# A change to a kernel

A Trainium2 kernel in Tile for eight cores. Each change is traced through the code before it is run; then its result is given, and at the end why.

## The inputs

From the reference program:

~~~python
kernel_name = 'mk_sandwich_d1_jaxref_r4_c40fd2'
_drawn_inputs = setup_float32
def setup_float32(seed: int=0):
    np.random.seed(seed)
    _w = jnp.asarray
    def _L0_attn_setup():
        import jax, jax.numpy as jnp
        import numpy as np
        D, E, N, D_DELTA, D_CONV = (512, 1024, 16, 128, 4)
        B_SZ, L = (1, 512)
        EPS = 1e-05
        def _silu(x):
            return x * jax.nn.sigmoid(x)
        key = jax.random.key(0)
        ks = jax.random.split(key, 16)
        s = lambda k, shape, scale: jax.random.normal(k, shape, dtype=jnp.float32) * scale
        return {'resid': s(ks[0], (B_SZ, L, D), 1.0), 'norm_w': jnp.ones((D,), jnp.float32), 'W_skip': s(ks[1], (D, E), D ** (-0.5)), 'W_in': s(ks[2], (D, E), D ** (-0.5)), 'conv_w': s(ks[3], (D_CONV, 1, E), D_CONV ** (-0.5)), 'conv_b': s(ks[4], (E,), 0.02), 'W_delta_1': s(ks[5], (E, D_DELTA), E ** (-0.5)), 'W_delta_2': s(ks[6], (D_DELTA, E), D_DELTA ** (-0.5)), 'b_delta_2': s(ks[7], (E,), 0.02), 'W_B': s(ks[8], (E, N), E ** (-0.5)), 'W_C': s(ks[9], (E, N), E ** (-0.5)), 'A_log': s(ks[10], (E, N), 0.5), 'W_D': jnp.ones((E,), jnp.float32), 'W_out': s(ks[11], (E, D), E ** (-0.5))}
    _L0_attn_in = _L0_attn_setup()
    def _L0_ffn_setup():
        import jax, jax.numpy as jnp
        import numpy as np
        TOP_K = 8
        key = jax.random.key(0)
        k1, k2, k3 = jax.random.split(key, 3)
        B, S, H, E = (4, 1024, 512, 64)
        hidden_states = jax.random.normal(k1, (B, S, H), dtype=jnp.float32)
        router_weight = jax.random.normal(k2, (E, H), dtype=jnp.float32)
        router_bias = jnp.zeros((E,), dtype=jnp.float32)
        expert_bias = jax.random.normal(k3, (E, H), dtype=jnp.float32) * 0.1
        return {'hidden_states': hidden_states, 'router_weight': router_weight, 'router_bias': router_bias, 'expert_bias': expert_bias}
    _L0_ffn_in = _L0_ffn_setup()
    _d = {'L0_attn_resid': _L0_attn_in['resid'], 'L0_attn_norm_w': _L0_attn_in['norm_w'], 'L0_attn_W_skip': _L0_attn_in['W_skip'], 'L0_attn_W_in': _L0_attn_in['W_in'], 'L0_attn_conv_w': _L0_attn_in['conv_w'], 'L0_attn_conv_b': _L0_attn_in['conv_b'], 'L0_attn_W_delta_1': _L0_attn_in['W_delta_1'], 'L0_attn_W_delta_2': _L0_attn_in['W_delta_2'], 'L0_attn_b_delta_2': _L0_attn_in['b_delta_2'], 'L0_attn_W_B': _L0_attn_in['W_B'], 'L0_attn_W_C': _L0_attn_in['W_C'], 'L0_attn_A_log': _L0_attn_in['A_log'], 'L0_attn_W_D': _L0_attn_in['W_D'], 'L0_attn_W_out': _L0_attn_in['W_out'], 'L0_ffn_router_weight': _L0_ffn_in['router_weight'], 'L0_ffn_router_bias': _L0_ffn_in['router_bias'], 'L0_ffn_expert_bias': _L0_ffn_in['expert_bias']}
    _x0 = _d['L0_attn_resid']
    _d['L0_attn_resid'] = jax.random.normal(jax.random.fold_in(jax.random.key(0), 1), (2, 2048, 512), dtype=_x0.dtype)
    del _x0
    return _d
def setup_float32(seed=0):
    import zlib
    import numpy as np
    out = dict(_drawn_inputs(seed))
    spreads = {'L0_attn_norm_w': (1.0, 0.2), 'L0_attn_W_D': (1.0, 0.2), 'L0_ffn_router_bias': (0.0, 2.0)}
    factors = {'L0_attn_conv_b': 5.701, 'L0_attn_b_delta_2': 22.238}
    for name, (base, spread) in spreads.items():
        noise = np.random.default_rng([zlib.crc32(name.encode()), seed]).standard_normal(out[name].shape)
        drawn = base * np.exp(spread * noise) if base else spread * noise
        out[name] = jnp.asarray(drawn.astype(out[name].dtype))
    for name, factor in factors.items():
        out[name] = (out[name] * factor).astype(out[name].dtype)
    return out
def setup_inputs():
    return {k: jnp.asarray(v).astype(jnp.bfloat16) for k, v in setup_float32(0).items()}
~~~

## The kernel

This version passes the check below.

~~~python
from contextlib import ExitStack
import numpy as np
import concourse.bass as bass
from concourse import mybir
BF = mybir.dt.bfloat16
F32 = mybir.dt.float32
ACT = mybir.ActivationFunctionType
OP = mybir.AluOpType
AX = mybir.AxisListType
GROUPS = [list(range(8))]
EPS = 1e-5
def input_shard_spec():
    all8 = ("core_a", "core_b", "hbm")
    return {
        "L0_attn_resid": ("core_a", None, None),
        "L0_attn_W_delta_2": (None, all8),
        "L0_attn_b_delta_2": (all8,),
        "L0_attn_A_log": (all8, None),
        "L0_attn_W_D": (all8,),
    }
def kernel(tc, ins, outs):
    nc = tc.nc
    resid = ins["L0_attn_resid"]
    out = outs[0]
    NCH = 4
    with ExitStack() as es:
        cst = es.enter_context(tc.sbuf_pool(name="cst", bufs=1))
        wk = es.enter_context(tc.sbuf_pool(name="wk", bufs=2))
        pg = es.enter_context(tc.psum_pool(name="pg", bufs=1))
        def psum(shape, dt=F32, tag="ps", bufs=2):
            return pg.tile(shape, dt, name=tag, tag=tag, bufs=bufs)
        ones = cst.tile([128, 512], BF, name="ones")
        nc.vector.memset(ones[:], 1.0)
        xh = cst.tile([16, 512], BF, name="xh")
        nc.gpsimd.memset(xh[:], 0.0)
        rows = cst.tile([64, 128], BF, name="rows")
        nc.gpsimd.memset(rows[:], 0.0)
        j = nc.sync.partition_id() % 4
        xa = cst.tile([128, NCH, 512], BF, name="xa")
        rv = resid[0].rearrange("(c r) d -> r c d", c=NCH)
        nc.sync.dma_start(out=xa[:, 0, :], in_=rv[bass.ds(j * 128, 128), 0, :])
        nc.sync.dma_start(out=xh[0:3, :], in_=resid[0, bass.ds(j * 125 + (j // 2) * 3 + (j // 3) * 3, 3), :])
        hv = resid[0, 509 : 509 + 1536, :].rearrange("(c r) d -> r c d", c=3)
        for c in range(3):
            nc.sync.dma_start(out=xh[3 + 3 * c : 6 + 3 * c, :], in_=hv[bass.ds(j * 128, 3), c, :])
        mtab = nc.inline_tensor(np.array([[0.0], [1.0], [1.0], [1.0]], dtype=np.float32), name="halomask")
        mask = cst.tile([128, 1], F32, name="mask")
        nc.sync.dma_start(out=mask[:], in_=mtab[bass.ds(j, 1), :].to_broadcast([128, 1]))
        win = cst.tile([128, 4, 1024], BF, name="win")
        wsk = cst.tile([128, 4, 1024], BF, name="wsk")
        wd1 = cst.tile([128, 8, 128], BF, name="wd1")
        wbc = cst.tile([128, 8, 32], BF, name="wbc")
        wd2 = cst.tile([128, 128], BF, name="wd2")
        alog = cst.tile([128, 16], BF, name="alog")
        wout = cst.tile([128, 8, 512], BF, name="wout")
        rw = cst.tile([64, 512], BF, name="rw")
        rb = cst.tile([128, 64], BF, name="rb")
        eb = cst.tile([64, 512], BF, name="eb")
        cbr = cst.tile([128, 1024], BF, name="cbr")
        nc.vector.memset(cbr[:], 0.0)
        nc.scalar.dma_start(out=rows[0:32, :], in_=ins["L0_attn_conv_w"].rearrange("k o (e p) -> (k o e) p", p=128))
        nc.scalar.dma_start(out=rows[32:36, :], in_=ins["L0_attn_norm_w"].rearrange("(k p) -> k p", p=128))
        for h in range(2):
            nc.scalar.dma_start(out=win[:, 2 * h : 2 * h + 2, :], in_=ins["L0_attn_W_in"].rearrange("(k p) e -> p k e", p=128)[:, 2 * h : 2 * h + 2, :])
        nc.gpsimd.dma_start(out=alog[:], in_=ins["L0_attn_A_log"][:, :])
        nc.gpsimd.dma_start(out=rows[44:45, :], in_=ins["L0_attn_b_delta_2"][None, :])
        nc.gpsimd.dma_start(out=rows[45:46, :], in_=ins["L0_attn_W_D"][None, :])
        nc.sync.dma_start(out=wd1[:], in_=ins["L0_attn_W_delta_1"].rearrange("(k p) e -> p k e", p=128))
        nc.sync.dma_start(out=cbr[0:1, :], in_=ins["L0_attn_conv_b"][None, :])
        nc.sync.dma_start(out=xa[:, 1:NCH, :], in_=rv[bass.ds(j * 128, 128), 1:NCH, :])
        nc.sync.dma_start(out=wbc[:, :, 0:16], in_=ins["L0_attn_W_B"].rearrange("(k p) e -> p k e", p=128))
        nc.sync.dma_start(out=wbc[:, :, 16:32], in_=ins["L0_attn_W_C"].rearrange("(k p) e -> p k e", p=128))
        nc.sync.dma_start(out=wd2[:], in_=ins["L0_attn_W_delta_2"][:, :])
        nc.sync.dma_start(out=wsk[:], in_=ins["L0_attn_W_skip"].rearrange("(k p) e -> p k e", p=128))
        nc.sync.dma_start(out=wout[:], in_=ins["L0_attn_W_out"].rearrange("(k p) e -> p k e", p=128))
        nc.sync.dma_start(out=rw[:], in_=ins["L0_ffn_router_weight"][:, :])
        nc.sync.dma_start(out=rb[:], in_=ins["L0_ffn_router_bias"][None, :].to_broadcast([128, 64]))
        nc.sync.dma_start(out=eb[:], in_=ins["L0_ffn_expert_bias"][:, :])
        ET = mybir.EngineType
        es.enter_context(tc.manual_schedule(engines={ET.PE, ET.Activation, ET.DVE, ET.Pool}))
        def warm(n):
            w = psum([128, 512], tag="tp", bufs=1)
            for _ in range(n):
                nc.tensor.matmul(w[:], ones[:, 0:128], ones[:], start=True, stop=True)
        warm(18)
        ident = cst.tile([128, 128], BF, name="ident")
        nc.gpsimd.affine_select(out=ident[:], in_=ones[:, 0:128], pattern=[[-1, 128]], compare_op=OP.is_equal, fill=0.0, base=0, channel_multiplier=1)
        mhalf = cst.tile([128, 2], F32, name="mhalf")
        nc.vector.memset(mhalf[:], -0.5)
        halves = cst.tile([128, 128], BF, name="halves")
        nc.vector.memset(halves[:], 0.5)
        cols = cst.tile([128, 64], F32, name="cols")
        colsb = cst.tile([128, 64], BF, name="colsb")
        cdiag = cst.tile([128, 33, 128], BF, name="cdiag")
        def columns():
            rp = psum([128, 64], BF)
            nc.tensor.transpose(rp[:], rows[:], ident[0:64, 0:64])
            nc.vector.tensor_copy(cols[:], rp[:])
            nc.vector.tensor_scalar(colsb[:], rp[:], 0.5, None, OP.mult)
        def conv_diags():
            cd = cdiag[:, 0:32, :].rearrange("p (k e) f -> p k e f", k=4)
            cb = colsb[:, 0:32].rearrange("p (k e) -> p k e", k=4)
            for h in range(2):
                nc.gpsimd.affine_select(
                    out=cd[:, :, 4 * h : 4 * h + 4, :], in_=cb[:, :, 4 * h : 4 * h + 4, None].to_broadcast([128, 4, 4, 128]),
                    pattern=[[0, 4], [0, 4], [-1, 128]], compare_op=OP.is_equal, fill=0.0, base=0, channel_multiplier=1)
            nc.gpsimd.affine_select(
                out=cdiag[:, 32, :], in_=cols[:, 45:46].to_broadcast([128, 128]),
                pattern=[[-1, 128]], compare_op=OP.is_equal, fill=0.0, base=0, channel_multiplier=1)
        negA = cst.tile([128, 16], F32, name="negA")
        dummy = cst.tile([128, 2], F32, name="dummy")
        def table(f):
            nc.scalar.activation(dummy[:, 0:1], ones[:, 0:1], f)
        def rsqrt_(dst, src, P):
            nc.gpsimd.tensor_tensor(dst, src, mhalf[:P, 0 : src.shape[1]], OP.pow)
        def stats(src, P, tag):
            st = wk.tile([128, 6], F32, name="st" + tag)
            mv = wk.tile([128, 2], F32, name="mv" + tag, bufs=NCH)
            nc.vector.bn_stats(st[:P], src)
            nc.vector.bn_aggr(mv[:P], st[:P])
            return mv
        def front_norm(src, P, tag):
            mv = stats(src, P, tag)
            t = wk.tile([128, 2], F32, name="t" + tag)
            nc.vector.tensor_scalar(t[:P, 0:1], mv[:P, 1:2], 1.0 + EPS, EPS * EPS, OP.mult, OP.add)
            nc.vector.tensor_scalar(t[:P, 1:2], mv[:P, 1:2], EPS, None, OP.add)
            r = wk.tile([128, 2], F32, name="r" + tag, bufs=NCH)
            rsqrt_(r[:P], t[:P], P)
            yield
            xn = wk.tile([128, 512], BF, name="xn" + tag, bufs=3 if P == 128 else 1)
            nc.vector.tensor_scalar(xn[:P], src, mv[:P, 0:1], r[:P, 0:1], OP.subtract, OP.mult)
            yield xn, mv, r
        xT = cst.tile([128, 4, NCH, 131], BF, name="xT")
        sk = cst.tile([128, 8, NCH, 128], BF, name="sk")
        xl = cst.tile([128, NCH, 512], BF, name="xl")
        xns = {}
        def norm_src(c):
            return (xh[:], 16, "h") if c == "h" else (xa[:, c, :], 128, "f")
        def norm_stats(cs):
            gs = [front_norm(*norm_src(c)) for c in cs]
            for g in gs:
                next(g)
            for c, g in zip(cs, gs):
                xns[c] = next(g)
        def norm_T(c):
            xn, mv, r = xns[c]
            tp = psum([128, 4, 128], BF)
            for k in range(4):
                nc.tensor.transpose(tp[:, k, :], xn[:, k * 128 : k * 128 + 128], ident[:])
            nc.vector.tensor_tensor(xT[:, :, c, 3:131], tp[:], cols[:, 32:36, None].to_broadcast([128, 4, 128]), OP.mult)
        def norm_xl(c):
            xn, mv, r = xns[c]
            nc.vector.tensor_scalar(xl[:, c, :], xa[:, c, :], mv[:, 0:1], r[:, 1:2], OP.subtract, OP.mult)
        def halo_T():
            xnh = xns["h"][0]
            hp = psum([128, 4, 16], BF)
            for k in range(4):
                nc.tensor.transpose(hp[:, k, :], xnh[0:16, k * 128 : k * 128 + 128], ident[0:16, 0:16])
            nc.vector.tensor_tensor(
                xT[:, :, :, 0:3], hp[:, :, 0:12].rearrange("p k (c t) -> p k c t", c=4),
                cols[:, 32:36, None, None].to_broadcast([128, 4, 4, 3]), OP.mult)
            nc.vector.tensor_scalar(xT[:, :, 0, 0:3], xT[:, :, 0, 0:3], mask[:, 0:1], None, OP.mult)
        Xs, Gs = {}, {}
        def XG(c):
            return Xs[c], Gs[c]
        fr = {}
        def front_in(c, g, tag="ps", bufs=2):
            if g == 0:
                fr[c] = wk.tile([128, 8, 131], BF, name="xin", bufs=1)
            xin = fr[c]
            g0 = 3 * g
            gn = min(3, 8 - g0)
            ip = psum([128, 3, 131], tag=tag, bufs=bufs)
            for e in range(gn):
                for k in range(4):
                    nc.tensor.matmul(ip[:, e], win[:, k, (g0 + e) * 128 : (g0 + e) * 128 + 128], xT[:, k, c, :], start=(k == 0), stop=(k == 3))
            yield
            nc.scalar.activation(xin[:, g0 : g0 + gn], ip[:, 0:gn], ACT.Copy)
            yield
        def front_conv(c, g, silu, tag="ps", bufs=2):
            if g == 0:
                fr[c] = (fr[c], wk.tile([128, 8, 128], BF, name="xs", bufs=2))
            xin, xs = fr[c]
            cp = psum([128, 4, 128], tag=tag, bufs=bufs)
            for e in range(4):
                et = 4 * g + e
                nc.tensor.matmul(cp[:, e], cbr[:, et * 128 : et * 128 + 128], halves[:], start=True, stop=False)
                for k in range(4):
                    nc.tensor.matmul(cp[:, e], cdiag[:, k * 8 + et, :], xin[:, et, k : k + 128], start=False, stop=(k == 3))
            yield
            o = xs[:, 4 * g : 4 * g + 4]
            if silu:
                nc.scalar.activation(o, cp[:], ACT.Silu, scale=2.0)
                yield
            else:
                th = wk.tile([128, 4, 128], F32, name="tanh", bufs=1)
                nc.scalar.activation(th[:], cp[:], ACT.Tanh)
                yield True
                nc.vector.scalar_tensor_tensor(o, th[:], 1.0, cp[:], OP.add, OP.mult)
        def front_proj(c, tag="ps", bufs=2):
            xs = fr[c][1]
            G = wk.tile([128, 160], BF, name="G", bufs=2)
            dp = psum([128, 160], tag=tag, bufs=bufs)
            for et in range(8):
                nc.tensor.matmul(dp[:, 0:128], wd1[:, et, :], xs[:, et, :], start=(et == 0), stop=(et == 7))
            for et in range(8):
                nc.tensor.matmul(dp[:, 128:160], xs[:, et, :], wbc[:, et, :], start=(et == 0), stop=(et == 7))
            yield
            nc.scalar.activation(G[:], dp[:], ACT.Copy)
            fr[c] = (xs, G)
            yield
        def exchange(c):
            xs, G = fr[c]
            X = wk.tile([128, 8, 128], BF, name="X", bufs=3)
            GA = wk.tile([128, 8, 160], BF, name="GA", bufs=3)
            with tc.collective(replica_groups=GROUPS, shared_outs=[X[:], GA[:]], sems=2) as cc:
                i1 = cc.remote_dma_broadcast_einops(GA[:], G[:], remote_sem=cc.sems[1], repeat="R P F -> S P R F")
                i0 = cc.remote_dma_broadcast_einops(X[:], xs[:], remote_sem=cc.sems[0], rearrange="R P S F -> S P R F")
                cc.wait_inc(cc.sems[1], i1, acquire=[GA[:]])
                cc.wait_inc(cc.sems[0], i0, acquire=[X[:]])
            Xs[c], Gs[c] = X, GA
        def skip(c, g):
            sp = psum([128, 4, 128])
            for e in range(4):
                et = 4 * g + e
                for k in range(4):
                    nc.tensor.matmul(sp[:, e], wsk[:, k, et * 128 : et * 128 + 128], xT[:, k, c, 3:131], start=(k == 0), stop=(k == 3))
            yield
            th = wk.tile([128, 4, 128], F32, name="tanh", bufs=1)
            nc.scalar.activation(th[:], sp[:], ACT.Tanh, scale=0.5)
            yield True
            nc.vector.scalar_tensor_tensor(sk[:, 4 * g : 4 * g + 4, c, :], th[:], 1.0, sp[:], OP.add, OP.mult)
        pos = ""
        def goto(p, times=1):
            for _ in range(times):
                yield
                while pos != p:
                    yield
        def in_step(*groups):
            for g in groups:
                yield from goto("P")
                next(g)
                dve = next(g)
                if dve:
                    yield from goto("D", 2)
                for _ in g:
                    pass
        def in_pairs(g0, g1):
            yield from goto("P")
            next(g0)
            next(g0)
            yield from goto("P")
            next(g1)
            next(g1)
            yield from goto("D", 2)
            for _ in g0:
                pass
            yield from goto("D")
            for _ in g1:
                pass
        def at_once(*groups):
            for g in groups:
                for _ in g:
                    pass
        KD, KC = 5, 5
        DB, DC = {}, {}
        def diag(q, which):
            c, p = divmod(q, 8)
            _, GA = XG(c)
            D = wk.tile([128, 2, 8, 128], BF, name="D" + "BC"[which], bufs=(KD, KC)[which])
            o = 128 + 16 * which + 2 * p
            for i in range(2):
                nc.gpsimd.affine_select(
                    out=D[:, i], in_=GA[:, :, o + i : o + i + 1].to_broadcast([128, 8, 128]),
                    pattern=[[0, 8], [-1, 128]], compare_op=OP.is_equal, fill=0.0, base=0, channel_multiplier=1)
            (DB, DC)[which][q] = D
        state = cst.tile([128, 16, 2], F32, name="state")
        pre = {}
        late = False
        def scan_pre(c):
            nonlocal late
            X, GA = XG(c)
            d = wk.tile([128, 2, 512], F32, name="d")
            head = c == 0
            if not head:
                yield from goto("P")
            dps = []
            for b in range(2):
                dps.append(psum([128, 4, 128]))
                nc.tensor.matmul(dps[b][:], wd2[:], GA[:, 4 * b : 4 * b + 4, 0:128], start=True, stop=True)
            if not head:
                yield from goto("F")
            for b in range(2):
                nc.scalar.activation(d[:, b, :].rearrange("p (r f) -> p r f", r=4), dps[b][:], ACT.Softplus, bias=cols[:, 44:45])
            late = not head
            dxT = wk.tile([128, 8, 128], BF, name="dxT")
            pre[c] = (d, dxT)
            if head:
                st_a(0)
                st_a(1)
                st_a(2)
            else:
                yield from goto("D")
            dx = wk.tile([128, 8, 128], BF, name="dx", bufs=1)
            eng = nc.vector if head else nc.gpsimd
            for b in range(2):
                eng.tensor_tensor(dx[:, 4 * b : 4 * b + 4], d[:, b, :].rearrange("p (r f) -> p r f", r=4), X[:, 4 * b : 4 * b + 4, :], OP.mult)
            if not head:
                yield from goto("P", 2)
            for b in range(2):
                tp = psum([128, 4, 128], BF)
                for r in range(4):
                    nc.tensor.transpose(tp[:, r, :], dx[:, 4 * b + r, :], ident[:])
                if head:
                    nc.vector.tensor_copy(dxT[:, 4 * b : 4 * b + 4], tp[:])
                else:
                    nc.scalar.activation(dxT[:, 4 * b : 4 * b + 4], tp[:], ACT.Copy)
                if b == 0 and not head:
                    yield from goto("E")
        NS = NCH * 16
        As, Bs, Hs, HTs = {}, {}, {}, {}
        def st_a(s):
            if s >= NS:
                return
            c, n = divmod(s, 16)
            d = pre[c][0]
            a = wk.tile([128, 2, 512], F32, name="a", bufs=4)
            nc.scalar.activation(a[:].rearrange("p b f -> p (b f)"), d[:].rearrange("p b f -> p (b f)"), ACT.Exp, scale=negA[:, n : n + 1])
            As[s] = a
        def st_b(s, b):
            if s >= NS:
                return
            c, n = divmod(s, 16)
            dxT = pre[c][1]
            D = DB[s // 2]
            bp = psum([128, 4, 128], tag="bp", bufs=3)
            for r in range(4):
                nc.tensor.matmul(bp[:, r, :], dxT[:, 4 * b + r, :], D[:, s % 2, 4 * b + r, :], start=True, stop=True)
            Bs[s, b] = bp
        def st_scan(s, b):
            c, n = divmod(s, 16)
            if s % 2 == 0 and b == 0:
                Hs[s // 2] = wk.tile([128, 2, 2, 512], BF, name="h", bufs=3)
            h = Hs[s // 2]
            init = 0.0 if c == 0 else state[:, n, b : b + 1]
            nc.vector.tensor_tensor_scan(h[:, s % 2, b, :], As[s][:, b, :], Bs.pop((s, b))[:].rearrange("p r f -> p (r f)"), init, OP.mult, OP.add)
            if s % 2 == 0 and b == 0 and s:
                carry(s // 2 - 1)
        def carry(q):
            c, p = divmod(q, 8)
            if c + 1 < NCH:
                nc.vector.tensor_copy(state[:, 2 * p : 2 * p + 2, :], Hs[q][:, :, :, 511])
        def st_t(s, bs=(0, 1)):
            h = Hs[s // 2]
            n = len(bs)
            tp = psum([128, 8, 128], BF, tag="tp", bufs=1)
            hT = wk.tile([128, 8, 128], BF, name="hT", bufs=3)
            lo, hi = 4 * bs[0], 4 * bs[-1] + 4
            for r in range(lo, hi):
                nc.tensor.transpose(tp[:, r, :], h[:, s % 2, r // 4, (r % 4) * 128 : (r % 4) * 128 + 128], ident[:])
            yield
            nc.scalar.activation(hT[:, lo:hi], tp[:, lo:hi], ACT.Copy)
            HTs[s] = hT
        yps, Ys = {}, {}
        def st_y(s, bs=(0, 1)):
            if s < 0:
                return
            c, n = divmod(s, 16)
            X, _ = XG(c)
            if n == 0:
                yps[c] = [psum([128, 512], tag=f"yp{b}", bufs=1) for b in range(2)]
                for b in range(2):
                    nc.tensor.matmul(yps[c][b][:].rearrange("p (r f) -> p r f", r=4), cdiag[:, 32, :], X[:, 4 * b : 4 * b + 4, :], start=True, stop=False)
            yp = yps[c]
            hT = HTs.pop(s)
            D = DC[s // 2]
            for r in range(4 * bs[0], 4 * bs[-1] + 4):
                nc.tensor.matmul(yp[r // 4][:, (r % 4) * 128 : (r % 4) * 128 + 128], hT[:, r, :], D[:, s % 2, r, :], start=False, stop=(n == 15 and r % 4 == 3))
        def y_out(c):
            yp = yps[c]
            ysb = wk.tile([128, 8, 128], BF, name="ysb", bufs=1)
            for b in range(2):
                o = ysb[:, 4 * b : 4 * b + 4].rearrange("p r f -> p (r f)")
                if c + 1 < NCH or b == 0:
                    nc.scalar.activation(o, yp[b][:], ACT.Copy, scale=0.5)
                else:
                    nc.vector.tensor_scalar(o, yp[b][:], 0.5, None, OP.mult)
            Y = wk.tile([128, 8, 128], BF, name="Y")
            with tc.collective(replica_groups=GROUPS, shared_outs=[Y[:]], sems=1) as cc:
                inc = cc.remote_dma_broadcast_einops(Y[:], ysb[:], remote_sem=cc.sems[0], rearrange="R P S F -> S P R F")
                cc.wait_inc(cc.sems[0], inc, acquire=[Y[:]])
            Ys[c] = Y
        rwT = cst.tile([128, 4, 64], BF, name="rwT")
        def ffn_weights():
            for i, t in enumerate((rw, eb)):
                yield from goto("P")
                t2 = wk.tile([128, 512], BF, name="x1", bufs=1)
                m = wk.tile([64, 1], F32, name="wm")
                nc.scalar.activation(t2[0:64, :], t[:], ACT.Copy, scale=-1.0 / 512, accum_out=m[:])
                nc.gpsimd.tensor_scalar(t[:], t[:], m[:], None, OP.add)
            yield from goto("P", 3)
            rwp = psum([128, 4, 64], BF)
            for k in range(4):
                nc.tensor.transpose(rwp[:, k, :], rw[:, k * 128 : k * 128 + 128], ident[0:64, 0:64])
            nc.scalar.activation(rwT[:], rwp[:], ACT.Copy)
        def small(name):
            return wk.tile([128, 1], F32, name=name)
        def out_gather(O, halves):
            w = 512 // halves
            with tc.collective(replica_groups=GROUPS, shared_outs=[O], sems=halves) as cc:
                x2 = yield
                incs = []
                for h in range(halves):
                    incs.append(cc.remote_dma_broadcast_einops(
                        O[:, :, h * w : h * w + w], x2[:, h * w : h * w + w], remote_sem=cc.sems[h], repeat="R P F -> S P R F"))
                    if h + 1 < halves:
                        yield
                for h in range(halves):
                    cc.wait_inc(cc.sems[h], incs[h], acquire=[O[:, :, h * w : h * w + w]])
            yield
        def out_store(c, O, hs, engines):
            for cs in hs:
                for b in range(2):
                    engines[b].dma_start(
                        out=out[b, c * 512 : c * 512 + 512, cs].rearrange("(r p) d -> p r d", p=128),
                        in_=O[:, 4 * b : 4 * b + 4, cs])
        def out_all(c, x2):
            O = wk.tile([128, 8, 512], BF, name="O", bufs=1)
            g = out_gather(O[:], 1)
            next(g)
            g.send(x2)
            out_store(c, O[:], [slice(0, 512)], (nc.sync, nc.sync))
        x2s = {}
        epst = cst.tile([128, 1], F32, name="epst")
        nc.gpsimd.memset(epst[:], EPS)
        def rstd(dst, var, name, fast):
            t = small("t" + name)
            if fast:
                nc.scalar.activation(t[:], var, ACT.Sqrt, bias=epst[:])
                nc.vector.reciprocal(dst, t[:])
            else:
                nc.gpsimd.tensor_scalar(t[:], var, EPS, None, OP.add)
                rsqrt_(dst, t[:], 128)
        def back(c):
            last = c == NCH - 1
            halves = [slice(0, 256), slice(256, 512)] if last else [slice(0, 512)]
            if last:
                O = win[:].rearrange("p k (a f) -> p (k a) f", f=512)
                gather = out_gather(O, 2)
                next(gather)
            ys = wk.tile([128, 8, 128], BF, name="ys", bufs=1)
            for h in range(2):
                nc.vector.tensor_tensor(ys[:, 4 * h : 4 * h + 4], Ys[c][:, 4 * h : 4 * h + 4], sk[:, 4 * h : 4 * h + 4, c, :], OP.mult)
            yield "P"
            ops = [psum([128, cs.stop - cs.start]) for cs in halves]
            for op, cs in zip(ops, halves):
                nc.tensor.matmul(op[:], ident[:], xl[:, c, cs], start=True, stop=False)
                for et in range(8):
                    if et == 4 and not last:
                        yield "P"
                    nc.tensor.matmul(op[:], ys[:, et, :], wout[:, et, cs], start=False, stop=(et == 7))
            yield "D"
            yield "D"
            st1 = wk.tile([128, 2, 6], F32, name="st1")
            mv1 = wk.tile([128, 2], F32, name="mv1")
            for h, op in enumerate(ops):
                nc.vector.bn_stats(st1[:, h], op[:])
            nc.vector.bn_aggr(mv1[:], st1[:, 0 : len(halves)])
            r1 = small("r1")
            rstd(r1[:], mv1[:, 1:2], "1", last)
            if last:
                table(ACT.Exp)
            yield "D"
            if c < 2:
                yield "D"
            x1 = wk.tile([128, 512], BF, name="x1", bufs=1)
            for op, cs in zip(ops, halves):
                nc.vector.scalar_tensor_tensor(x1[:, cs], op[:], r1[:], xa[:, c, cs], OP.mult, OP.add)
            mv2 = stats(x1[:], 128, "l2")
            r2 = small("r2")
            rstd(r2[:], mv2[:, 1:2], "2", False)
            f = wk.tile([128, 512], BF, name="f", bufs=1)
            k1 = small("k1")
            x1k = wk.tile([128, 512], F32, name="x1k", bufs=1)
            def side():
                eng = nc.vector if last else nc.gpsimd
                eng.tensor_scalar(f[:], x1[:], mv2[:, 0:1], r2[:], OP.subtract, OP.mult)
                nc.gpsimd.tensor_tensor(k1[:], mv1[:, 0:1], r1[:], OP.mult)
                eng.tensor_scalar(x1k[:], x1[:], k1[:], None, OP.subtract)
            if not last:
                side()
            yield "P"
            tp = psum([128, 4, 128], BF)
            for k in range(4):
                nc.tensor.transpose(tp[:, k, :], x1[:, k * 128 : k * 128 + 128], ident[:])
            x1T = wk.tile([128, 4, 128], BF, name="x1T", bufs=1)
            nc.scalar.activation(x1T[:], tp[:], ACT.Copy)
            yield "E"
            lp = psum([128, 64])
            for k in range(4):
                nc.tensor.matmul(lp[:], x1T[:, k, :], rwT[:, k, :], start=(k == 0), stop=(k == 3))
            yield "D"
            l = wk.tile([128, 64], F32, name="l")
            nc.vector.scalar_tensor_tensor(l[:], lp[:], r2[:], rb[:], OP.mult, OP.add)
            m8 = wk.tile([128, 8], F32, name="m8")
            nc.vector.max(m8[:], l[:])
            nm = small("nm")
            nc.vector.tensor_scalar(nm[:], m8[:, 0:1], -1.0, None, OP.mult)
            rep = wk.tile([128, 64], F32, name="rep")
            nc.vector.match_replace(rep[:], m8[:], l[:], -3.0e38)
            yield "P"
            ex = wk.tile([128, 64], F32, name="ex")
            sm = small("sm")
            nc.scalar.activation(ex[:], l[:], ACT.Exp, bias=nm[:], accum_out=sm[:])
            epsm = small("epsm")
            nc.gpsimd.tensor_scalar(epsm[:], sm[:], sm[:], EPS, OP.mult, OP.mult)
            yield "D"
            yield "D"
            if c < 2:
                yield "D"
            w = wk.tile([128, 64], BF, name="w")
            s8 = small("s8")
            nc.vector.scalar_tensor_tensor(w[:], rep[:], -1.0e38, ex[:], OP.is_lt, OP.mult, accum_out=s8[:])
            if last:
                side()
            yield "P"
            wp = psum([64, 128], BF)
            nc.tensor.transpose(wp[:], w[:], ident[:])
            wT = wk.tile([64, 128], BF, name="wT")
            nc.scalar.activation(wT[:], wp[:], ACT.Copy)
            if last:
                table(ACT.Sqrt)
            yield "E"
            bps = [psum([128, cs.stop - cs.start]) for cs in halves]
            for bp, cs in zip(bps, halves):
                nc.tensor.matmul(bp[:], wT[:], eb[:, cs], start=True, stop=True)
            yield "D"
            o2 = wk.tile([128, 512], F32, name="o2", bufs=1)
            r3 = small("r3")
            t3 = small("t3")
            for bp, cs in zip(bps, halves):
                nc.vector.scalar_tensor_tensor(o2[:, cs], f[:, cs], s8[:], bp[:], OP.mult, OP.add)
            if last:
                sq = wk.tile([128, 4, 128], BF, name="x1T", bufs=1)[:].rearrange("p k f -> p (k f)")
                q = [small("q0"), small("q1")]
                for h, cs in enumerate(halves):
                    nc.scalar.activation(sq[:, cs], o2[:, cs], ACT.Square, accum_out=q[h][:])
                nc.vector.tensor_scalar(t3[:], q[0][:], 1.0 / 512, epsm[:], OP.mult, OP.add)
                sd = small("sd")
                nc.scalar.activation(sd[:], q[1][:], ACT.Sqrt, bias=t3[:], scale=1.0 / 512)
                nc.vector.reciprocal(r3[:], sd[:])
            else:
                mv3 = stats(o2[:], 128, "l3")
                nc.gpsimd.tensor_tensor(t3[:], mv3[:, 1:2], epsm[:], OP.add)
                rsqrt_(r3[:], t3[:], 128)
            yield "D"
            if c < 2:
                yield "D"
            x2 = wk.tile([128, 512], BF, name="x2")
            for h, cs in enumerate(halves):
                nc.vector.scalar_tensor_tensor(x2[:, cs], o2[:, cs], r3[:], x1k[:, cs], OP.mult, OP.add)
                if last:
                    gather.send(x2) if h == 0 else next(gather)
            if last:
                out_store(c, O, halves, (nc.sync, nc.scalar))
            elif c == NCH - 2:
                x2s[c] = x2
            else:
                out_all(c, x2)
        def run(g):
            for _ in g:
                pass
        nc.scalar.activation(negA[:], alog[:], ACT.Exp)
        table(ACT.Silu)
        norm_stats([0, "h"])
        columns()
        norm_T(0)
        warm(5)
        halo_T()
        nc.vector.tensor_scalar(negA[:], negA[:], -1.0, None, OP.mult)
        conv_diags()
        norm_stats([1, 2, 3])
        at_once(*(front_in(0, g, "bp", 3) for g in range(3)))
        at_once(*(front_conv(0, g, True, "bp", 3) for g in range(2)))
        norm_T(1)
        at_once(front_proj(0, "bp", 3))
        table(ACT.Softplus)
        exchange(0)
        at_once(front_in(1, 0))
        for c in range(2, NCH):
            norm_T(c)
        nd, ndc, upto = 0, 0, 8
        def diags(s, most=99):
            nonlocal nd, ndc
            while most:
                most -= 1
                okd = nd < upto and 2 * (nd - KD) + 2 <= s
                okc = ndc < upto and 2 * (ndc - KC) + 4 <= s
                if okd and (nd - 1 <= ndc or not okc):
                    diag(nd, 0)
                    nd += 1
                elif okc:
                    diag(ndc, 1)
                    ndc += 1
                else:
                    return
        diags(0, 4)
        at_once(front_in(1, 1), front_in(1, 2))
        run(scan_pre(0))
        st_b(0, 0)
        st_b(0, 1)
        st_b(1, 0)
        for c in range(NCH):
            norm_xl(c)
        diags(0)
        now = 0
        def until(s):
            while now < s:
                yield
        def front(c):
            nonlocal upto
            pair = in_pairs if c < 3 else in_step
            yield from pair(front_conv(c, 0, False), front_conv(c, 1, False))
            yield from in_step(front_proj(c))
            exchange(c)
            upto = 8 * (c + 1)
        def background():
            yield from front(1)
            yield from in_step(*(front_in(2, g) for g in range(3)))
            yield from scan_pre(1)
            yield from in_pairs(skip(0, 0), skip(0, 1))
            yield from ffn_weights()
            yield from front(2)
            yield from until(21)
            yield from scan_pre(2)
            yield from in_step(skip(1, 0), skip(1, 1))
            yield from in_step(*(front_in(3, g) for g in range(3)))
            yield from front(3)
            yield from until(37)
            yield from scan_pre(3)
            yield from in_step(skip(2, 0), skip(2, 1), skip(3, 0), skip(3, 1))
        def placed(g):
            for p in g:
                yield from goto(p)
        def from_place(p, g):
            while pos != p:
                yield
            yield from g
        active = [background()]
        def hop(p):
            nonlocal pos
            pos = p
            for g in list(active):
                if next(g, StopIteration) is StopIteration:
                    active.remove(g)
        for s in range(NS):
            c, n = divmod(s, 16)
            now = s
            if not late:
                st_a(s + 3)
            st_scan(s, 0)
            st_b(s + 1, 1)
            st_y(s - 2)
            if c and n == 1:
                y_out(c - 1)
            hop("P")
            if s == NS - 1:
                run(st_t(s, (0,)))
            st_scan(s, 1)
            if c >= 1 and n == 3:
                active.append(from_place("D", placed(back(c - 1))))
            hop("D")
            st_b(s + 2, 0)
            if s < NS - 1:
                t = st_t(s)
                next(t)
                hop("E")
                run(t)
                if late:
                    st_a(s + 3)
                    late = False
                hop("F")
            diags(s + 1)
        while active:
            hop("P")
            hop("D")
            hop("E")
            hop("F")
        st_y(NS - 2)
        st_y(NS - 1, (0,))
        run(st_t(NS - 1, (1,)))
        st_y(NS - 1, (1,))
        y_out(NCH - 1)
        table(ACT.Sqrt)
        out_all(NCH - 2, x2s[NCH - 2])
        warm(9)
        run(back(NCH - 1))
~~~

## The check

Each version is built for the chip and then run in the instruction-level simulator with its race detector on. The run must end, and the outputs must be finite and agree with the reference within bounds. A version can fail by a data race, a semaphore race, a deadlock, NaN or inf, wrong values, a read of memory that it has not written, or a refusal by the build. The simulator fills memory that was never written with NaN and refuses most reads of bytes that still belong to an earlier tile. Tile gives a tile its slot at its first write; tiles of one tag take their slots in the order in which the code first writes them, while other ready work may be reordered; a deadlock over slots is found when the kernel is built. The race detector takes semaphore waits and drains, with what follows from them, as order. Queue order serves between TensorE's matmuls and transposes, except in the row-tile case below; on another engine it does not order a compute instruction's write after an earlier compute instruction's read, whatever the distance. It also counts as data races, when nothing orders them, two engines on one PSUM bank and 32-partition quadrant, reads included; two matmuls from different row tiles of one tiling mode into one bank and quadrant; and two Pool instructions in which different Q7 cores both read or both write the same 16 partitions, the cores being counted from each operand's start partition. A wait on an engine's compute instruction covers its earlier compute instructions. Most reads of SBUF or PSUM bytes last written under another tensor's name are refused, padding included.

## Change 1, to the kernel above

~~~diff
--- before.py
+++ after.py
@@ -150,7 +150,7 @@
             nc.vector.tensor_tensor(xT[:, :, c, 3:131], tp[:], cols[:, 32:36, None].to_broadcast([128, 4, 128]), OP.mult)
         def norm_xl(c):
             xn, mv, r = xns[c]
-            nc.vector.tensor_scalar(xl[:, c, :], xa[:, c, :], mv[:, 0:1], r[:, 1:2], OP.subtract, OP.mult)
+            nc.gpsimd.tensor_scalar(xl[:, c, :], xa[:, c, :], mv[:, 0:1], r[:, 1:2], OP.subtract, OP.mult)
         def halo_T():
             xnh = xns["h"][0]
             hp = psum([128, 4, 16], BF)
@@ -236,28 +236,37 @@
                 yield
                 while pos != p:
                     yield
+        held = 0
+        def slots(p, n=1):
+            while held + n > 2:
+                yield from goto(p)
+        def hold(n):
+            nonlocal held
+            held += n
         def in_step(*groups):
             for g in groups:
                 yield from goto("P")
+                yield from slots("P")
                 next(g)
                 dve = next(g)
                 if dve:
+                    hold(1)
                     yield from goto("D", 2)
+                    hold(-1)
                 for _ in g:
                     pass
         def in_pairs(g0, g1):
-            yield from goto("P")
-            next(g0)
-            next(g0)
-            yield from goto("P")
-            next(g1)
-            next(g1)
-            yield from goto("D", 2)
-            for _ in g0:
-                pass
-            yield from goto("D")
-            for _ in g1:
-                pass
+            for g in (g0, g1):
+                yield from goto("P")
+                yield from slots("P")
+                next(g)
+                next(g)
+                hold(1)
+            for g, n in ((g0, 2), (g1, 1)):
+                yield from goto("D", n)
+                for _ in g:
+                    pass
+                hold(-1)
         def at_once(*groups):
             for g in groups:
                 for _ in g:
@@ -277,6 +286,7 @@
         state = cst.tile([128, 16, 2], F32, name="state")
         pre = {}
         late = False
+        active = []
         def scan_pre(c):
             nonlocal late
             X, GA = XG(c)
@@ -284,12 +294,15 @@
             head = c == 0
             if not head:
                 yield from goto("P")
+                yield from slots("P", 2)
+                hold(2)
             dps = []
             for b in range(2):
                 dps.append(psum([128, 4, 128]))
                 nc.tensor.matmul(dps[b][:], wd2[:], GA[:, 4 * b : 4 * b + 4, 0:128], start=True, stop=True)
             if not head:
                 yield from goto("F")
+                hold(-2)
             for b in range(2):
                 nc.scalar.activation(d[:, b, :].rearrange("p (r f) -> p r f", r=4), dps[b][:], ACT.Softplus, bias=cols[:, 44:45])
             late = not head
@@ -300,14 +313,22 @@
                 st_a(1)
                 st_a(2)
             else:
-                yield from goto("D")
+                yield from goto("D", 2 if c == 1 else 1)
             dx = wk.tile([128, 8, 128], BF, name="dx", bufs=1)
-            eng = nc.vector if head else nc.gpsimd
+            eng = nc.vector if c < 2 else nc.gpsimd
             for b in range(2):
                 eng.tensor_tensor(dx[:, 4 * b : 4 * b + 4], d[:, b, :].rearrange("p (r f) -> p r f", r=4), X[:, 4 * b : 4 * b + 4, :], OP.mult)
+            g = scan_pre_T(c, dx, dxT)
+            if head:
+                run(g)
+            else:
+                active.append(g)
+        def scan_pre_T(c, dx, dxT):
+            head = c == 0
             if not head:
-                yield from goto("P", 2)
+                yield from goto("P", 1 if c < 2 else 4)
             for b in range(2):
+                yield from slots("EP"[b == 0])
                 tp = psum([128, 4, 128], BF)
                 for r in range(4):
                     nc.tensor.transpose(tp[:, r, :], dx[:, 4 * b + r, :], ident[:])
@@ -399,6 +420,7 @@
                 nc.scalar.activation(t2[0:64, :], t[:], ACT.Copy, scale=-1.0 / 512, accum_out=m[:])
                 nc.gpsimd.tensor_scalar(t[:], t[:], m[:], None, OP.add)
             yield from goto("P", 3)
+            yield from slots("P")
             rwp = psum([128, 4, 64], BF)
             for k in range(4):
                 nc.tensor.transpose(rwp[:, k, :], rw[:, k * 128 : k * 128 + 128], ident[0:64, 0:64])
@@ -452,6 +474,9 @@
             for h in range(2):
                 nc.vector.tensor_tensor(ys[:, 4 * h : 4 * h + 4], Ys[c][:, 4 * h : 4 * h + 4], sk[:, 4 * h : 4 * h + 4, c, :], OP.mult)
             yield "P"
+            while held > 1:
+                yield "P"
+            hold(1)
             ops = [psum([128, cs.stop - cs.start]) for cs in halves]
             for op, cs in zip(ops, halves):
                 nc.tensor.matmul(op[:], ident[:], xl[:, c, cs], start=True, stop=False)
@@ -476,6 +501,7 @@
             x1 = wk.tile([128, 512], BF, name="x1", bufs=1)
             for op, cs in zip(ops, halves):
                 nc.vector.scalar_tensor_tensor(x1[:, cs], op[:], r1[:], xa[:, c, cs], OP.mult, OP.add)
+            hold(-1)
             mv2 = stats(x1[:], 128, "l2")
             r2 = small("r2")
             rstd(r2[:], mv2[:, 1:2], "2", False)
@@ -490,18 +516,26 @@
             if not last:
                 side()
             yield "P"
+            while held > 1:
+                yield "P"
             tp = psum([128, 4, 128], BF)
             for k in range(4):
                 nc.tensor.transpose(tp[:, k, :], x1[:, k * 128 : k * 128 + 128], ident[:])
             x1T = wk.tile([128, 4, 128], BF, name="x1T", bufs=1)
             nc.scalar.activation(x1T[:], tp[:], ACT.Copy)
             yield "E"
+            while held > 1:
+                yield "E"
+            hold(1)
             lp = psum([128, 64])
             for k in range(4):
                 nc.tensor.matmul(lp[:], x1T[:, k, :], rwT[:, k, :], start=(k == 0), stop=(k == 3))
             yield "D"
+            if c < 2:
+                yield "D"
             l = wk.tile([128, 64], F32, name="l")
             nc.vector.scalar_tensor_tensor(l[:], lp[:], r2[:], rb[:], OP.mult, OP.add)
+            hold(-1)
             m8 = wk.tile([128, 8], F32, name="m8")
             nc.vector.max(m8[:], l[:])
             nm = small("nm")
@@ -518,12 +552,15 @@
             yield "D"
             if c < 2:
                 yield "D"
+                yield "D"
             w = wk.tile([128, 64], BF, name="w")
             s8 = small("s8")
             nc.vector.scalar_tensor_tensor(w[:], rep[:], -1.0e38, ex[:], OP.is_lt, OP.mult, accum_out=s8[:])
             if last:
                 side()
             yield "P"
+            while held > 1:
+                yield "P"
             wp = psum([64, 128], BF)
             nc.tensor.transpose(wp[:], w[:], ident[:])
             wT = wk.tile([64, 128], BF, name="wT")
@@ -531,15 +568,21 @@
             if last:
                 table(ACT.Sqrt)
             yield "E"
+            while held > 1:
+                yield "E"
+            hold(1)
             bps = [psum([128, cs.stop - cs.start]) for cs in halves]
             for bp, cs in zip(bps, halves):
                 nc.tensor.matmul(bp[:], wT[:], eb[:, cs], start=True, stop=True)
             yield "D"
+            if c < 2:
+                yield "D"
             o2 = wk.tile([128, 512], F32, name="o2", bufs=1)
             r3 = small("r3")
             t3 = small("t3")
             for bp, cs in zip(bps, halves):
                 nc.vector.scalar_tensor_tensor(o2[:, cs], f[:, cs], s8[:], bp[:], OP.mult, OP.add)
+            hold(-1)
             if last:
                 sq = wk.tile([128, 4, 128], BF, name="x1T", bufs=1)[:].rearrange("p k f -> p (k f)")
                 q = [small("q0"), small("q1")]
@@ -610,8 +653,6 @@
         st_b(0, 0)
         st_b(0, 1)
         st_b(1, 0)
-        for c in range(NCH):
-            norm_xl(c)
         diags(0)
         now = 0
         def until(s):
@@ -626,10 +667,10 @@
             upto = 8 * (c + 1)
         def background():
             yield from front(1)
-            yield from in_step(*(front_in(2, g) for g in range(3)))
+            yield from in_step(front_in(2, 0))
             yield from scan_pre(1)
+            yield from in_step(front_in(2, 1), front_in(2, 2))
             yield from in_pairs(skip(0, 0), skip(0, 1))
-            yield from ffn_weights()
             yield from front(2)
             yield from until(21)
             yield from scan_pre(2)
@@ -646,7 +687,7 @@
             while pos != p:
                 yield
             yield from g
-        active = [background()]
+        active.append(background())
         def hop(p):
             nonlocal pos
             pos = p
@@ -656,6 +697,10 @@
         for s in range(NS):
             c, n = divmod(s, 16)
             now = s
+            if n == 13:
+                norm_xl(c)
+            if s == 12:
+                active.append(ffn_weights())
             if not late:
                 st_a(s + 3)
             st_scan(s, 0)
~~~

### Trace

1. Hunks in order.
 - `norm_xl`: Vector to Pool, writes `xl`.
 - New counter `held` with `slots`/`hold`; `in_step` and `in_pairs` use it for the two "ps" PSUM slots.
 - `active = []` moves up.
 - `scan_pre`: takes two slots, one more "D" for chunk 1, `dx` on Vector for c < 2, transposes split into `scan_pre_T`, which is appended to `active`.
 - `ffn_weights`: a slot test before `rwp`.
 - `back`: slot tests, holds for `ops`, `lp`, `bps`, extra "D" for c < 2.
 - `norm_xl` calls move from the head to n == 13.
 - `background`: `front_in(2, 0)` before `scan_pre(1)`, the other two after it; `ffn_weights` runs apart from s == 12.

2. Names. `held` and `active` are bound in `kernel` before any generator runs; only `hold` assigns, with `nonlocal`. `run` is defined before `run(scan_pre(0))`. With held = 0 the head's `scan_pre_T` yields nowhere, so both halves of `dxT` are written before `st_b(0, 0)`. `"EP"[b == 0]` gives "P", then "E". All names resolve.

3. Pool `norm_xl`: SBUF bf16 in and out, fp32 [128,1] scalars, no PSUM. The Trainium skill's PSUM page bars GpSimd from PSUM only, and no operand is there. Are `mv` and `r` still alive at n = 13? Tags "mvf" and "rf" have `bufs=NCH` = 4 and exactly four tiles are made, so none is displaced; `back` uses "mvl2", "mvl3", "r1". `xl[:, 0]` is written at s = 13 and read by `back(0)` at s = 20; chunk 3 is written at s = 61 and read after the loop. `xn` is unpacked but not read. Order holds.

4. First trips. `in_pairs(front_conv(1, ..))`: first group at s1 P (held 1), second at s2 P (held 2), releases at s3 D and s4 D. `front_proj(1)` and `exchange(1)` at s5 P. `front_in(2, 0)` at s6 P. `scan_pre(1)`: s7 P with held 0, hold 2; s7 F releases and issues Softplus; `dx` at s9 D. `scan_pre_T(1)` first steps at s9 E, then b = 0 at s10 P and b = 1 at s10 E. The first reader, `st_b(16, 0)`, is at s14 D, and `st_a(16)` is at s13, so `dxT` and `d` are in time. `late` is set at s7 F: s8 skips the early `st_a(11)` and issues it after hop E of s8; a(11) is needed at s11.

5. Could "tanh" with `bufs=1` lock? In `in_pairs` the second Tanh (s2 P) waits for the Vector read at s3 D. Vector first needs scans 2 and 3, whose `a` was issued at s0 or earlier and whose matmuls go out by the start of s2. None waits on the blocked Scalar queue. The order is the same for `skip(0, ..)` at s12/s13, released at s14 D and s15 D.

6. `ffn_weights` beside that pair. It steps at s12 P, body i = 0 at s13 P, i = 1 at s14 P, then P at s15, s16, s17. Its Scalar op at s13 queues behind the second Tanh, hence behind Vector at s14 D; the Pool `tensor_scalar(t[:], ...)` waits on it and blocks later Pool work. Does Vector need a later diagonal before s14 D? Scan 14 uses DB[7], issued once 2·(7−5)+2 = 6 ≤ s; DB[8] needs 8. Both are ahead of the blocked Pool instruction, so no cycle.

7. Can the slot test delay `rwT` past its reader? `front(2)` takes slots at s16 P and s17 P and releases at s18 D and s19 D. At s17 P and s18 P held is 2, so `ffn_weights` waits; at s19 P held is 1 and `rwp` proceeds. `back(0)` reads `rwT` at s26 E. The "x1" tag sees both `t2` tiles before `x1` at s24 D. The delay is harmless.

8. Middle trip. `back(0)` starts at s19 D, holds 1 at s20 P, finishes the matmuls at s21 P, reads `op` at s22 D and s24 D, releases. `scan_pre(2)` passes `until(21)`, asks at s22 P, and 1 + 2 > 2 keeps it out through s24 P; it enters at s25 P, being ahead of `back(0)` in `active`. `back(0)` then sees held 2 and waits to s26 P. At s25 F the two slots go back. `dx` is issued on Pool at s26 D; `scan_pre_T(2)` waits four P places from s26 E: s27, 28, 29, 30.

9. The narrow place: `st_b(32, 0)` at s30 D reads `dxT[0:4]`, `st_b(32, 1)` at the start of s31 reads `dxT[4:8]`. Does `slots` postpone either write? `back(0)` holds for `lp` from s26 E to s28 D. `skip(1, 0)` holds s27 P to s28 D, `skip(1, 1)` s29 P to s30 D. At s30 P held is 1, so b = 0 goes; at s30 E held is 0, so b = 1 goes. Both precede their readers in code, with one place to spare. `st_a(32)` at s29 finds `pre[2]`, set at s25 F.

10. Chunk 3. `front_conv(3, 0)` s34 P to s35 D, `front_conv(3, 1)` s36 P to s37 D, while `back(1)` holds s36 P to s40 D: held peaks at 2. `front_proj(3)` at s38 P sees held 1 and proceeds. `scan_pre(3)` asks at s39 P and enters at s41 P; `dx` at s42 D; transposes at s46 P and s46 E. `skip(2, 1)` holds s45 P to s46 D and `back(1)` released `lp` at s44 D, so held is 1 and then 0. `st_b(48, 0)` at s46 D and `st_b(48, 1)` at s47 follow.

11. Do uncounted tiles ask for a third slot? `tp`, `wp`, `rwp` and `front_in` are evacuated by Scalar at once and enter only with held at most 1. `front_in(3, 2)` at s33 P sees held 1 from `bps`, released at s34 D. Sequential temporaries share the free slot, which the pool gives back on release.

12. Last trip. `back(2)` starts at s51 D, `x1` at s55 D, `lp` from s56 E to s57 D, `w` at s59 D, `bps` s60 E to s61 D, `x2` at s62 D, so `x2s[2]` exists. `back(3)` runs with held 0: its `while held > 1` loops never spin, and its two `ops` fill two free slots. Sharing of `sk`, `win` and `O` is unchanged: `skip(3, 1)` ends at s50 D and `front_in(3, ..)` at s33 P.

13. `dx` on Vector for chunk 1 multiplies fp32 by bf16 in SBUF as the head does; it waits on `exchange(1)`, issued at s5, which depends on nothing later. The interior of `tc.collective` is not printed; its call order stays 0, 1, then y_out, 2, and so on, identical on every core.

14. Weighing: no access was found unordered, and no slot wait closes a cycle. The riskiest new access is `st_b(32, 1)` on `dxT`; `yield from slots("EP"[b == 0])` passes at s30 E. The forecast is a pass; the remaining doubt is a miscounted place in that hand schedule.

Verdict before the run: it passes the check (chance of passing: 87 in 100).

### Result

The version passed the check.

## Why change 1 passed

A near version deadlocked:

~~~text
concourse.bass_interp.DeadlockException: Deadlock detected!
Tile ps_1632 (needed by I-1633, InstMatmult from kernel.py::290) is waiting for a slot of tag 'ps' (without tag= or offset=, a tile's tag is its name) of pool 'pg' (bufs=2); all of that tag's slots are held by ps_1545, ps_1630.
If the tiles on a line above must be live at the same time, raise bufs= for their tag or give some of them another tag.
Core 0, ins I-1644, InstMatmult from kernel.py::338 deadlocked waiting for instruction I-1633, InstMatmult from kernel.py::290 to start in instruction I-1644
[cut]
~~~

From that version to this one (the hunks that bear on the fault; 13 others are left out):

~~~diff
--- before.py
+++ after.py
@@ -237,26 +237,35 @@
                 while pos != p:
                     yield
+        held = 0
+        def slots(p, n=1):
+            while held + n > 2:
+                yield from goto(p)
+        def hold(n):
+            nonlocal held
+            held += n
         def in_step(*groups):
             for g in groups:
                 yield from goto("P")
+                yield from slots("P")
                 next(g)
                 dve = next(g)
                 if dve:
+                    hold(1)
                     yield from goto("D", 2)
+                    hold(-1)
                 for _ in g:
                     pass
         def in_pairs(g0, g1):
-            yield from goto("P")
-            next(g0)
-            next(g0)
-            yield from goto("P")
-            next(g1)
-            next(g1)
-            yield from goto("D", 2)
-            for _ in g0:
-                pass
-            yield from goto("D")
-            for _ in g1:
-                pass
+            for g in (g0, g1):
+                yield from goto("P")
+                yield from slots("P")
+                next(g)
+                next(g)
+                hold(1)
+            for g, n in ((g0, 2), (g1, 1)):
+                yield from goto("D", n)
+                for _ in g:
+                    pass
+                hold(-1)
         def at_once(*groups):
             for g in groups:
@@ -285,4 +295,6 @@
             if not head:
                 yield from goto("P")
+                yield from slots("P", 2)
+                hold(2)
             dps = []
             for b in range(2):
@@ -291,4 +303,5 @@
             if not head:
                 yield from goto("F")
+                hold(-2)
             for b in range(2):
                 nc.scalar.activation(d[:, b, :].rearrange("p (r f) -> p r f", r=4), dps[b][:], ACT.Softplus, bias=cols[:, 44:45])
@@ -453,4 +475,7 @@
                 nc.vector.tensor_tensor(ys[:, 4 * h : 4 * h + 4], Ys[c][:, 4 * h : 4 * h + 4], sk[:, 4 * h : 4 * h + 4, c, :], OP.mult)
             yield "P"
+            while held > 1:
+                yield "P"
+            hold(1)
             ops = [psum([128, cs.stop - cs.start]) for cs in halves]
             for op, cs in zip(ops, halves):
@@ -477,4 +502,5 @@
             for op, cs in zip(ops, halves):
                 nc.vector.scalar_tensor_tensor(x1[:, cs], op[:], r1[:], xa[:, c, cs], OP.mult, OP.add)
+            hold(-1)
             mv2 = stats(x1[:], 128, "l2")
             r2 = small("r2")
~~~

The easiest place to break is `scan_pre(2)`, which needs both "ps" slots while `back(0)` still holds one for `ops`. By the printed places, `ops` is written at s20 P and last read, by the `x1` operation, at s24 D; `scan_pre(2)` asks at s22 P. `yield from slots("P", 2)` sees held = 1 and waits until s25 P, after `hold(-1)` in `back`.

The near version lacks that wait. Counting its lines puts I-1633 at `matmul(dps[b][:], wd2[:], ...)` and I-1644 at the `st_b` matmul. ps_1630 is then the first `dps` tile and ps_1632 the second; ps_1545 is likely the `ops` tile of `back(0)`, which the message does not name.

The cycle follows. TensorE stops at I-1633. The Softplus that frees ps_1630 lies behind the `hT` copy of s22, whose transposes lie behind I-1633. The read that frees the `ops` tile lies behind scans that need later `st_b` matmuls.

The deciding rule, from the message and the code: two slots, and a matmul that waits for a third holds every later matmul of its engine's written order. In the kernel before the change, the longer background brought `scan_pre(2)` to s27 P, after s24 D.

On a chip. No chip run of this version is shown, and a pass in the simulator leaves that open.

The trace in hindsight. The forecast was right. One step is false in a detail that changes nothing. Step 11 has `front_in(3, 2)` at s33 P see held 1 from `bps`, released at s34 D. With the four "D" places before `w` for c < 2, `w` comes at s32 D, and `bps` holds its slot from s33 E to s35 D. So `front_in(3, 2)` sees held 0, and it is `front_conv(3, 0)` at s34 P that sees held 1 and enters. Step 8 decided it: held 1 plus 2 exceeds 2, so entry moves from s22 P to s25 P. Recounting the rest of steps 4 to 12 gives the same places, including `dxT` at s30 P and s30 E before `st_b(32, 0)` and `st_b(32, 1)`, and `rwp` at s19 P. Step 14 named the `dxT` deadline as the riskiest access; the near version shows that the larger risk was the slot cycle that step 8 had already closed. Step 13 rested on the unprinted interior of `tc.collective`; `cc.wait_inc` only declares the count, so that call itself blocks no engine. The result shows that no miscounted place, the one in step 11 included, broke the run.

To carry over. When a change moves work between interleaved generators that share a two-slot PSUM tag, count the tiles live at each place; where one asks for a third, check whether the reads that free a slot depend on matmuls written after the request.
